# A change to a kernel

A Trainium2 kernel in Tile. Each change is traced through the code before it is run; then its result is given, and at the end why.

## The inputs

From the reference program:

~~~python
kernel_name = 'mk_conv_seq_d4_conv_nhwc256_5b2b37'
~~~

The reference program's inputs, by name, type and shape:

~~~text
x: float32 [4, 64, 256, 256]
L0_conv_z: float32 [1, 256, 33]
L0_conv_Xw1: float32 [33, 64]
L0_conv_Xb1: float32 [64]
L0_conv_Xw2: float32 [64, 64]
L0_conv_Xb2: float32 [64]
L0_conv_Xw3: float32 [64, 64]
L0_conv_Xb3: float32 [64]
L0_conv_Xwo: float32 [64, 64]
L0_conv_Xfreq: float32 [1, 64]
L0_conv_Yw1: float32 [33, 64]
L0_conv_Yb1: float32 [64]
L0_conv_Yw2: float32 [64, 64]
L0_conv_Yb2: float32 [64]
L0_conv_Yw3: float32 [64, 64]
L0_conv_Yb3: float32 [64]
L0_conv_Ywo: float32 [64, 64]
L0_conv_Yfreq: float32 [1, 64]
L0_conv_bias: float32 [64]
L1_conv_v: float32 [2, 1, 1, 256, 256]
L1_conv_conv_w: float32 [2, 64, 64]
L1_conv_tau: float32 [2, 1, 1, 256, 256]
L2_conv_z: float32 [1, 256, 33]
L2_conv_Xw1: float32 [33, 64]
L2_conv_Xb1: float32 [64]
L2_conv_Xw2: float32 [64, 64]
L2_conv_Xb2: float32 [64]
L2_conv_Xw3: float32 [64, 64]
L2_conv_Xb3: float32 [64]
L2_conv_Xwo: float32 [64, 64]
L2_conv_Xfreq: float32 [1, 64]
L2_conv_Yw1: float32 [33, 64]
L2_conv_Yb1: float32 [64]
L2_conv_Yw2: float32 [64, 64]
L2_conv_Yb2: float32 [64]
L2_conv_Yw3: float32 [64, 64]
L2_conv_Yb3: float32 [64]
L2_conv_Ywo: float32 [64, 64]
L2_conv_Yfreq: float32 [1, 64]
L2_conv_bias: float32 [64]
L3_conv_z: float32 [1, 256, 33]
L3_conv_Xw1: float32 [33, 64]
L3_conv_Xb1: float32 [64]
L3_conv_Xw2: float32 [64, 64]
L3_conv_Xb2: float32 [64]
L3_conv_Xw3: float32 [64, 64]
L3_conv_Xb3: float32 [64]
L3_conv_Xwo: float32 [64, 64]
L3_conv_Xfreq: float32 [1, 64]
L3_conv_Yw1: float32 [33, 64]
L3_conv_Yb1: float32 [64]
L3_conv_Yw2: float32 [64, 64]
L3_conv_Yb2: float32 [64]
L3_conv_Yw3: float32 [64, 64]
L3_conv_Yb3: float32 [64]
L3_conv_Ywo: float32 [64, 64]
L3_conv_Yfreq: float32 [1, 64]
L3_conv_bias: float32 [64]
~~~

## The kernel

This version passes the check below.

~~~python
import math
from contextlib import ExitStack
import numpy as np
import concourse.bass as bass
import concourse.tile as tile
from concourse import mybir
from concourse._compat import with_exitstack
F32 = mybir.dt.float32
AF = mybir.ActivationFunctionType
ALU = mybir.AluOpType
PSUM = bass.MemoryType.PSUM
DRAM = bass.MemoryType.DRAM
P = 128
B, C, N = 4, 64, 256
ROW = 64
BLOCKS = N // ROW
HALF = N // 2
EMB, ORDER = 33, 64
CONV = ("L0_conv_", "L2_conv_", "L3_conv_")
NL = len(CONV)
PERIOD = N + ROW
ITEMS = 3
SPAN = ITEMS * PERIOD
REPEATS = 12
SHARED = 16
COPIES = 2 * REPEATS * ITEMS
FIRST = 4
APART = 10
GROUPS = 2
NB = B // GROUPS
CI = 4 // NB
M = CI * NB
PAD = 128
ROUNDS = C // CI
HALVES = 2 * ROUNDS
STEPS = C
FULL = 2
A_PIECES = 2 * BLOCKS + 2
C_PIECES = 4 * BLOCKS + 2
AHEAD = 3
SHRINK = (1, 2, 3, 5, 6, 10, 11, 12, 14, 15)
SHRINK_FIRST = (8, 9, 10, 11, 12, 13, 14, 15, 16, 17)
W = 2 * N
PAIR = 2 * 2 * ROUNDS * NB * W + NB * W
IMAGES = (GROUPS, NB, ROUNDS, CI, BLOCKS, ROW, N)
TO_ROUNDS = (0, 2, 1, 5, 3, 4, 6)
INV_2PI = float(np.float32(1.0 / (2.0 * math.pi)))
ROUND = 12582912.0
C1 = 6.28125
C2 = float(np.float32(round((2.0 * math.pi - C1) * 2**21) / 2**21))
C3 = float(np.float32(2.0 * math.pi - C1 - C2))
PI = float(np.nextafter(np.float32(math.pi), np.float32(0.0)))
@with_exitstack
def conv_haar_kernel(
    ctx: ExitStack, tc: tile.TileContext, x, zT, w1, wbd, cols, wo, decay, wo_first, decay_first, bias, forward, inverse, pack, v, tau, per_level, v_rows, out
):
    nc = tc.nc
    ctx.enter_context(tc.manual_schedule())
    const = ctx.enter_context(tc.tile_pool(name="const", bufs=1))
    dram = ctx.enter_context(tc.tile_pool(name="dram", bufs=1, space=DRAM))
    def coefficients(name):
        return dram.tile([CI, STEPS // 2, PAIR], F32, tag=name, name=name)
    coef = [coefficients(f"coef{g}") for g in range(GROUPS)]
    mixed = [coefficients(f"mixed{g}") for g in range(GROUPS)]
    unshrunk = coefficients("unshrunk")
    thresholds = dram.tile([STEPS, 2, SHARED, 2 * W + PAD], F32, tag="thresholds", name="thresholds")
    filt = [dram.tile([ROUNDS, 2, REPEATS, ITEMS, PERIOD], F32, tag=f"filt{l}", name=f"filt{l}") for l in range(NL)]
    def pool(name, bufs, stack=ctx, **kw):
        return stack.enter_context(tc.tile_pool(name=name, bufs=bufs, reuse_waits="tile", **kw))
    ac = pool("ac", 2)
    acps = pool("acps", 4, space=PSUM)
    def big(tag, name, bufs):
        return ac.tile([P, 2 * M, N], F32, tag=tag, name=name, bufs=bufs)
    def blocks(images):
        return images.rearrange("p (i k) j -> p i k j", i=2)
    rings = [acps]
    asked = [0]
    def banks(name):
        ring = rings[asked[0] % len(rings)]
        asked[0] += 1
        return [ring.tile([P, 2, N], F32, tag="ps", name=f"{name}_{r}") for r in range(2)]
    def load_x(t):
        grp, r = divmod(t, ROUNDS)
        xs = big("in", f"x_{t}", 3)
        n = CI if grp == 0 else 2 * M
        for k in range(0, 2 * M, n):
            at = x[grp, r, :, k * N : (k + n) * N]
            nc.sync.dma_start(xs[:, k : k + n].rearrange("p n k -> p (n k)"), at)
        return xs
    def load_toeplitz(l, t):
        both = ac.tile([P, SPAN - ROW], F32, tag="toep", name=f"toep{l}_{t}", bufs=4)
        for r in range(2):
            for g in range(2):
                start = filt[l].offset + ((t % ROUNDS * 2 + r) * REPEATS + g) * SPAN - g * ROW // 2
                src = bass.AP(filt[l].tensor, start, [[SPAN - 4, 8], [SPAN - 1, 4], [1, SPAN - ROW]])
                at = r * ROW + g * ROW // 2
                nc.sync.dma_start(both[at : at + ROW // 2], src)
        return both
    early = ctx.enter_context(ExitStack())
    mp = early.enter_context(tc.tile_pool(name="mlp", bufs=1))
    mps = early.enter_context(tc.tile_pool(name="mlp_ps", bufs=2, space=PSUM))
    rings += [acps, pool("wide", 2, early, space=PSUM)]
    def constant(name, src, shape):
        t = mp.tile(shape, F32, tag=name, name=f"{name}_sb")
        nc.sync.dma_start(t, src)
        return t
    z_sb = constant("z", zT, [EMB, NL, N])
    w1_sb = constant("w1", w1, [EMB, NL, P])
    cols_sb = constant("cols", cols, [P, NL, 4])
    wbd_sb = [constant("wbd0", wbd[:, 0], [P, 2, P])]
    wo_first_sb = constant("wo_first", wo_first, [P, FIRST, COPIES])
    decay_first_sb = constant("decay_first", decay_first, [COPIES, FIRST, N])
    decay_sb = constant("decay", decay, [HALVES, ITEMS, N])
    wo_sb = constant("wo", wo, [P, NL, ITEMS, HALVES])
    def network(ls):
        n = len(ls)
        halves = 2 if ls == [0] else 1
        width = N // halves
        st = {}
        def part(name, c):
            return mp.tile([P, n, width], F32, tag=f"{name}{n}_{c}", name=f"{name}{ls[0]}_{c}", bufs=1)
        def columns(c):
            return slice(c * width, (c + 1) * width)
        def product(d, c):
            ps = st["ps", c] = mps.tile([P, n, width], F32, tag="ps", name=f"mlp_ps{ls[0]}{d}{c}")
            for e, l in enumerate(ls):
                if d == 0:
                    w, data = w1_sb[:, l, :], z_sb[:, l, columns(c)]
                else:
                    w, data = wbd_sb[l][:, d - 1, :], st["h"][:, e, columns(c)]
                nc.tensor.matmul(ps[:, e, :], w, data, start=True, stop=True)
        def shift(d, c):
            u, k, ps = part("u", c), part("k", c), st["ps", c]
            for e, l in enumerate(ls):
                nc.vector.tensor_scalar(
                    u[:, e, :], ps[:, e, :], cols_sb[:, l, d : d + 1], cols_sb[:, l, 3:4], ALU.add, ALU.mult
                )
            st["u", c], st["k", c] = u, k
        def reduce(step, c):
            u, k = st["u", c], st["k", c]
            if step == 0:
                nc.vector.tensor_scalar(k, u, INV_2PI, ROUND, ALU.mult, ALU.add)
            elif step == 1:
                nc.vector.tensor_scalar(k, k, ROUND, None, ALU.subtract)
            elif step < 5:
                nc.vector.scalar_tensor_tensor(u, k, -(C1, C2, C3)[step - 2], u, ALU.mult, ALU.add)
            else:
                nc.vector.tensor_scalar(u, u, PI, -PI, ALU.min, ALU.max)
        def sine(c):
            if c == 0:
                st["next"] = mp.tile([P, n, N], F32, tag=f"h{n}", name=f"h{ls[0]}", bufs=2)
            nc.scalar.activation(st["next"][:, :, columns(c)], st["u", c], AF.Sin)
            if c == halves - 1:
                st["h"] = st["next"]
        def repeated(r):
            ps = mps.tile([COPIES, N], F32, tag="ps", name=f"mlp_first{r}")
            nc.tensor.matmul(ps, wo_first_sb[:, r], st["h"][:, 0], start=True, stop=True)
            t = repeats[r]
            nc.vector.tensor_tensor(t[:, :N], ps, decay_first_sb[:, r], ALU.mult)
            nc.sync.dma_start(filt[0][r].rearrange("h c k e -> (h c k) e"), t)
        def last(e, k):
            l = ls[e]
            if k == 0:
                filters[l] = mp.tile([HALVES, ITEMS, PERIOD], F32, tag=f"padded{l}", name=f"padded{l}")
                nc.vector.memset(filters[l], 0.0)
            ps = st[l, k] = mps.tile([HALVES, N], F32, tag="ps", name=f"mlp_out{l}_{k}")
            nc.tensor.matmul(ps, wo_sb[:, l, k], st["h"][:, e, :], start=True, stop=True)
        def decayed(e, k):
            l = ls[e]
            nc.vector.tensor_tensor(filters[l][:, k, :N], st[l, k], decay_sb[:, k], ALU.mult)
        pieces = []
        for d in range(3):
            for c in range(halves):
                pieces += [lambda d=d, c=c: product(d, c), lambda d=d, c=c: shift(d, c)]
                pieces += [lambda k=k, c=c: reduce(k, c) for k in range(6)] + [lambda c=c: sine(c)]
        if ls == [0]:
            pieces += [lambda r=r: repeated(r) for r in range(2)]
            pieces += [lambda r=r: first_toep.append(load_toeplitz(0, r)) for r in range(2)]
            pieces += [lambda r=r: repeated(r) for r in range(2, FIRST)]
        ends = [(f, e, k) for e in range(n) for k in range(ITEMS) for f in (last, decayed)]
        return pieces + [lambda f=f, e=e, k=k: f(e, k) for f, e, k in ends]
    filters = {}
    first_toep = []
    repeats = [mp.tile([COPIES, PERIOD], F32, tag=f"first{r}", name=f"first{r}") for r in range(FIRST)]
    for t in repeats:
        nc.gpsimd.memset(t, 0.0)
    def spread(l, begin, end, parts):
        def put(copies):
            at = slice(2 * begin, 2 * end)
            src = filters[l][at].rearrange("p k e -> p (k e)").unsqueeze(1)
            to = filt[l].rearrange("t h c k e -> (t h) c (k e)")[at, copies]
            nc.sync.dma_start(to, src.to_broadcast([2 * (end - begin), copies.stop - copies.start, SPAN]))
        n = REPEATS // parts
        return [lambda c=c: put(slice(c * n, (c + 1) * n)) for c in range(parts)]
    first_x = [load_x(0)]
    forward_sb = const.tile([P, ROW], F32, tag="forward", name="forward_sb")
    nc.sync.dma_start(forward_sb, forward)
    inverse_sb = const.tile([P, ROW], F32, tag="inverse", name="inverse_sb")
    nc.sync.dma_start(inverse_sb, inverse)
    bias_sb = const.tile([P, NL * C], F32, tag="bias", name="bias_sb")
    nc.sync.dma_start(bias_sb, bias.partition_broadcast(P))
    for p in network([0]):
        p()
    def half(r):
        return slice(r * ROW, (r + 1) * ROW)
    def merged(one, other):
        both = [((k + 0.5) / len(of), p) for of in (one, other) for k, p in enumerate(of)]
        return [p for _, p in sorted(both, key=lambda x: x[0])]
    rest = []
    rest.append(lambda: wbd_sb.extend(constant(f"wbd{l}", wbd[:, l], [P, 2, P]) for l in (1, 2)))
    for p in network([1, 2]):
        rest += [lambda: None, p]
    for copy in spread(1, 0, ROUNDS, REPEATS // 2) + spread(2, 0, ROUNDS, REPEATS // 2):
        rest += [lambda: None] * (2 * APART - 4) + [copy]
    tau_sb = mp.tile([P, 2, W], F32, tag="tau", name="tau_sb")
    per_level_sb = mp.tile([P, N], F32, tag="per_level", name="per_level_sb")
    def load_thresholds():
        nc.sync.dma_start(per_level_sb, per_level.partition_broadcast(P))
        nc.sync.dma_start(tau_sb.rearrange("p i w -> p (i w)"), tau)
    def scale_thresholds():
        rows = tau_sb.rearrange("p i (h k) -> p (i h) k", k=N)
        nc.vector.tensor_tensor(rows, rows, per_level_sb.unsqueeze(1).to_broadcast([P, 4, N]), ALU.mult)
    def put_thresholds(copies):
        n = copies.stop - copies.start
        of = tau_sb.rearrange("p i w -> p (i w)").unsqueeze(1).to_broadcast([P, n, 2 * W])
        nc.sync.dma_start(thresholds.rearrange("s r c w -> (s r) c w")[:, copies, : 2 * W], of)
    puts = [lambda n=n: put_thresholds(slice(n, n + 1)) for n in range(SHARED)]
    rest = merged(rest, [lambda: None] * 2 + [load_thresholds, lambda: None, scale_thresholds] + puts)
    TILES = [(r, c) for r in range(2) for c in range(2)]
    def toeplitz(ps, data, t, j):
        for k in range(BLOCKS):
            for r, c in TILES:
                nc.tensor.matmul(
                    ps[r][half(c), j % 2, k * ROW :],
                    data[half(r), c, k, bass.ts(j, ROW)],
                    t(r, c)[:, : N - k * ROW],
                    start=k == 0,
                    stop=k == BLOCKS - 1,
                    tile_position=(r * ROW, c * ROW),
                )
    def haar(ps, pairs, matrix):
        for r, c in TILES:
            nc.tensor.matmul(
                ps[r][half(c)].rearrange("p h k -> p (h k)"),
                matrix[half(r)],
                pairs(r, c).rearrange("p h k -> p (h k)"),
                start=True,
                stop=True,
                tile_position=(r * ROW, c * ROW),
            )
    def filters_x(toep):
        return lambda r, c: toep[half(r), c * PERIOD : c * PERIOD + N]
    def filters_y(toep):
        return lambda r, c: toep[half(r), CI * PERIOD :]
    def forward_free(src, dst, name):
        cur, half = src, HALF
        whole = dst.rearrange("p n (k q) -> p n k q", k=BLOCKS)
        to = dst.rearrange("p n (k q) -> p (n k) q", k=BLOCKS)
        while half > 0:
            sums = nxt = None
            if half > 1:
                nxt = ac.tile([P, 2 * M, half], F32, tag=f"h{half}", name=f"{name}{half}", bufs=1)
                sums = nxt
            else:
                sums = whole[:, :, 0:1, 0]
            if half < BLOCKS:
                pair = cur.rearrange("p n (t q) -> p n t q", q=2)
                diffs = whole[:, :, half : 2 * half, 0]
            else:
                m = half // BLOCKS
                pair = cur.rearrange("p n (k t q) -> p (n k) t q", k=BLOCKS, q=2)
                diffs = to[:, :, m : 2 * m]
                sums = sums.rearrange("p n (k t) -> p (n k) t", k=BLOCKS)
            even, odd = pair[:, :, :, 0], pair[:, :, :, 1]
            nc.gpsimd.tensor_tensor(diffs, even, odd, ALU.subtract)
            yield
            nc.gpsimd.tensor_tensor(sums, even, odd, ALU.add)
            yield
            cur = nxt
            half //= 2
    def diffs(src, half):
        if half < BLOCKS:
            return src.rearrange("p n (k q) -> p n k q", k=BLOCKS)[:, :, half : 2 * half, 0]
        m = half // BLOCKS
        return src.rearrange("p n (k q) -> p (n k) q", k=BLOCKS)[:, :, m : 2 * m]
    def scales(src, power=1.0):
        half = 2
        while half < N:
            nc.scalar.mul(diffs(src, half), diffs(src, half), half**power)
            yield
            half *= 2
    def inverse_free(src, dst, name, engine, level):
        blocks = src.rearrange("p n (k q) -> p n k q", k=BLOCKS)
        cur, half = blocks[:, :, 0:1, 0], 1
        while half < N:
            o = dst
            if half < HALF:
                o = level(2 * half)
            d = diffs(src, half)
            if half < BLOCKS:
                s, pair = cur, o.rearrange("p n (t q) -> p n t q", q=2)
            else:
                s = cur.rearrange("p n (k t) -> p (n k) t", k=BLOCKS)
                pair = o.rearrange("p n (k t q) -> p (n k) t q", k=BLOCKS, q=2)
            for q, op in ((0, ALU.add), (1, ALU.subtract)):
                to = pair[:, :, :, q]
                if engine is nc.gpsimd:
                    engine.tensor_tensor(to, s, d, op)
                else:
                    engine.scalar_tensor_tensor(to, d, float(half * (1 - 2 * q)), s, ALU.mult, ALU.add)
                yield
            cur = o
            half *= 2
    waiting = []
    def later(op):
        waiting.append(op)
    def flush():
        ops = list(waiting)
        waiting.clear()
        for op in ops:
            op()
    def run(ops, count):
        for _ in range(count):
            next(ops, None)
    def all_rows(grp_tile, r, images, joined):
        parts = images.rearrange("(m q) (h n) k -> q m h (n k)", q=2, h=2)
        n = NB * W
        pairs = []
        for q in range(2):
            for h in (slice(0, 2),) if joined else (slice(0, 1), slice(1, 2)):
                at = grp_tile.offset + ((h.start * 2 + q) * ROUNDS + r) * n
                rows = [[PAIR, P // 2], [2 * ROUNDS * n, h.stop - h.start], [1, n]]
                pairs.append((bass.AP(grp_tile.tensor, at, rows), parts[q][:, h]))
        return pairs
    def phase_a():
        total = GROUPS * ROUNDS
        st = [dict() for _ in range(total)]
        def filters(t):
            if t < total:
                st[t]["toep"] = first_toep[t] if t < len(first_toep) else load_toeplitz(0, t)
        def load(t):
            if t < total:
                st[t]["x"] = first_x[t] if t < len(first_x) else load_x(t)
        def rows(t, j):
            s = st[t]
            if j == 0:
                s["y"] = big("t0", f"ay_{t}", 2)
            if j % 2 == 0:
                s["ps"] = banks(f"a1ps{j}_{t}")
            toeplitz(s["ps"], blocks(s["x"]), filters_x(s["toep"]), j)
            if j % 2:
                for r, ps in enumerate(s["ps"]):
                    y = blocks(s["y"])[:, r, j - 1 : j + 1]
                    later(lambda y=y, ps=ps: nc.scalar.copy(y, ps))
        def columns(t, j):
            s = st[t]
            if j == 0:
                s["x1"] = big("m0", f"x1_{t}", 2)
            if j % 2 == 0:
                s["ps2"] = banks(f"a2ps{j}_{t}")
            toeplitz(s["ps2"], blocks(s["y"]), filters_y(s["toep"]), j)
            if j % 2:
                for e, ps in enumerate(s["ps2"]):
                    later(lambda e=e, ps=ps: residual(t, e, j, ps))
            if j == BLOCKS - 1:
                s["fw"] = big("m1", f"fw_{t}", 2)
                s["ops"] = forward_free(s["x1"], s["fw"], f"f{t}_")
        def residual(t, e, j, ps):
            s = st[t]
            c = t % ROUNDS * CI + e
            to, old = (blocks(s[name])[:, e, j - 1 : j + 1] for name in ("x1", "x"))
            nc.vector.scalar_tensor_tensor(to, old, bias_sb[:, c : c + 1], ps, ALU.mult, ALU.add)
        def product(t, bp):
            s = st[t]
            if bp == 0:
                s["f"] = big("out", f"f_{t}", 2)
            two = banks(f"a3ps{bp}_{t}")
            fw = blocks(s["fw"])
            haar(two, lambda r, c: fw[half(r), c, 2 * bp : 2 * bp + 2], forward_sb)
            for b, ps in enumerate(two):
                f = s["f"][:, 4 * bp + 2 * b : 4 * bp + 2 * b + 2]
                copy = nc.scalar.copy if bp else nc.vector.tensor_copy
                later(lambda f=f, ps=ps, copy=copy: copy(f, ps))
        def store(t):
            for to, f in all_rows(coef[t // ROUNDS], t % ROUNDS, st[t]["f"], t >= ROUNDS):
                nc.sync.dma_start(to, f)
            st[t].clear()
        middle = BLOCKS + 2
        def piece(t, j):
            flush()
            if t == 0 and j == 0:
                filters(0)
                filters(1)
                load(0)
                load(1)
            if j == 1 and t < 2:
                copies[t]()
            if j == 2:
                filters(t + 2)
            if j < middle and 1 < t:
                run(st[t - 2]["ops"], 3 if j < BLOCKS else 2)
            if j < BLOCKS:
                if t < total:
                    rows(t, j)
            elif j < middle:
                if 2 < t:
                    product(t - 3, j - BLOCKS)
            elif 0 < t <= total:
                columns(t - 1, j - middle)
            if j == middle + 1 and t > 2:
                store(t - 3)
            if j == A_PIECES - 1:
                load(t + 2)
        copies = spread(0, FIRST, ROUNDS, 2)
        pieces = [lambda t=t, j=j: piece(t, j) for t in range(total) for j in range(A_PIECES)]
        last = [lambda: [piece(total, j) for j in range(BLOCKS + 1)]]
        last += [lambda j=j: piece(total, j) for j in range(BLOCKS + 1, A_PIECES)]
        last += [lambda bp=bp: (flush(), product(total - 2, bp)) for bp in range(2)]
        t = total - 1
        end = [lambda: (flush(), run(st[t]["ops"], 16), store(t - 1))]
        end += [lambda bp=bp: (flush(), product(t, bp)) for bp in range(2)]
        end.append(lambda: (flush(), store(t)))
        return pieces, last, end
    def phase_b(grp):
        units = 2 * STEPS
        mixers = []
        def raw(u):
            return grp == GROUPS - 1 and u % 2 == 1 and FULL <= u // 2 < STEPS
        st = [dict() for _ in range(STEPS)]
        un = [dict() for _ in range(units)]
        pieces = []
        def step_of(ap, s, images):
            n = NB * W
            at = ap.offset + s // 2 * PAIR + s % 2 * P // CI * n
            rows = bass.AP(ap.tensor, at, [[n, P // CI], [STEPS // 2 * PAIR, CI], [1, n]])
            return rows, images.rearrange("p b w -> p (b w)")
        def load_f(s):
            if s >= STEPS:
                return
            d = st[s]
            d["f"] = bp.tile([P, NB, W], F32, tag="ft", name=f"ft_{grp}_{s}", bufs=4)
            rows, f = step_of(coef[grp], s, d["f"])
            nc.sync.dma_start(f, rows)
        def load_v(s):
            if s >= STEPS:
                return
            d = st[s]
            d["v"], d["tau"] = [], []
            def fetch(first, count, tag):
                t = bp.tile([P, 2, count, W], F32, tag=tag, name=f"{tag}_{grp}_{first}_{s}", bufs=3)
                at = slice(first * W, (first + count) * W)
                nc.sync.dma_start(t[:, 0].rearrange("p i w -> p (i w)"), v[s, :, at])
                of = thresholds[s].rearrange("r c w -> (r c) w")[:, at].unsqueeze(1).to_broadcast([2 * SHARED, C // SHARED, count * W])
                nc.sync.dma_start(t[:, 1].rearrange("p i w -> p (i w)"), of)
                d["v"] += [t[:, 0, i] for i in range(count)]
                d["tau"] += [t[:, 1, i] for i in range(count)]
            fetch(0, 2 if grp < GROUPS - 1 else 1, "v")
            if grp == GROUPS - 1 and not raw(2 * s + 1):
                fetch(1, 1, "raw")
        def four(name, at, b, tag, bufs):
            tiles = [st[s][name] for s in range(2)]
            tiles.append(bp.tile([P, NB, W], F32, tag=tag, name=f"spare_{name}_{grp}_{b}", bufs=bufs))
            return [t[at, b, bass.ts(h, N)] for t in tiles for h in range(2)]
        def join(image):
            a, b, c, d, t, u = four("f", half(image), image, "m", 3)
            op = nc.vector.tensor_tensor
            op(t, a, b, ALU.add)
            op(b, a, b, ALU.subtract)
            op(u, c, d, ALU.add)
            op(d, c, d, ALU.subtract)
            nc.vector.tensor_scalar(c, b, math.sqrt(2.0), None, ALU.mult)
            nc.vector.tensor_scalar(d, d, math.sqrt(2.0), None, ALU.mult)
            op(a, t, u, ALU.add)
            op(b, t, u, ALU.subtract)
        def part():
            a, b, c, d, t, u = four("g", half(0), slice(0, NB), "x", 2)
            op = nc.vector.tensor_tensor
            yield op(t, a, b, ALU.add)
            yield op(b, a, b, ALU.subtract)
            yield nc.vector.tensor_scalar(u, c, math.sqrt(2.0), None, ALU.mult)
            yield op(a, t, u, ALU.add)
            yield nc.vector.tensor_scalar(d, d, math.sqrt(2.0), None, ALU.mult)
            yield op(c, b, d, ALU.add)
            yield op(d, b, d, ALU.subtract)
            yield op(b, t, u, ALU.subtract)
        parted = part()
        def mix(u):
            s, i = divmod(u, 2)
            un[u]["f4"] = bps.tile([P, NB, W], F32, tag="f4", name=f"f4_{grp}_{u}", bufs=1)
            for b in range(NB):
                for r in range(2):
                    q = r ^ b
                    nc.tensor.matmul(
                        un[u]["f4"][half(q), b, :],
                        mixers[0][half(r), bass.ts(i, C)],
                        st[s]["f"][half(r), b],
                        start=True,
                        stop=True,
                        tile_position=(r * ROW, q * ROW),
                    )
        def both(u, name):
            return st[u // 2][name][u % 2].unsqueeze(1).to_broadcast([P, NB, W])
        def multiply(u):
            if raw(u):
                t = st[u // 2]["raw"] = bp.tile([P, NB, W], F32, tag="raw", name=f"raw_{grp}_{u}", bufs=3)
                nc.vector.tensor_copy(t, un[u]["f4"])
                return
            un[u]["x"] = bp.tile([P, NB, W], F32, tag="x", name=f"x_{grp}_{u}", bufs=2)
            nc.vector.tensor_tensor(un[u]["x"], un[u]["f4"], both(u, "v"), ALU.mult)
        def sign(u):
            if raw(u):
                return
            un[u]["m"] = bp.tile([P, NB, W], F32, tag="m", name=f"m_{grp}_{u}", bufs=3)
            nc.scalar.activation(un[u]["m"], un[u]["x"], AF.Sign)
        def magnitude(u):
            if raw(u):
                return
            if grp == GROUPS - 1:
                un[u]["a"] = un[u]["x"]
            else:
                un[u]["a"] = bps.tile([P, NB, W], F32, tag="a", name=f"a_{grp}_{u}", bufs=1)
            nc.scalar.activation(un[u]["a"], un[u]["x"], AF.Abs)
        def less(u):
            if raw(u):
                return
            nc.vector.tensor_tensor(un[u]["a"], un[u]["a"], both(u, "tau"), ALU.subtract)
        def threshold(u):
            if raw(u):
                return
            nc.vector.scalar_tensor_tensor(un[u]["m"], un[u]["a"], 0.0, un[u]["m"], ALU.max, ALU.mult)
        def exchange(s):
            st[s]["other"] = bp.tile([P, W], F32, tag="other", name=f"other_{grp}_{s}", bufs=2)
            for q in range(2):
                nc.scalar.copy(st[s]["other"][half(q)], st[s]["f"][half(1 - q), 1])
        def add(u):
            s, i = divmod(u, 2)
            if raw(u):
                un[u].clear()
                return
            m = un[u]["m"]
            if i:
                nc.gpsimd.tensor_tensor(st[s]["g"], st[s]["g"], m, ALU.add)
            else:
                g = st[s]["g"] = bp.tile([P, NB, W], F32, tag="gt", name=f"gt_{grp}_{s}", bufs=3)
                nc.gpsimd.tensor_tensor(g[:, 0], m[:, 0], st[s]["f"][:, 0], ALU.add)
                nc.gpsimd.tensor_tensor(g[:, 1], m[:, 1], st[s]["other"], ALU.add)
            un[u].clear()
        def store(s):
            to, g = step_of(mixed[grp], s, st[s]["g"])
            nc.sync.dma_start(to, g)
            st[s].clear()
        def store_raw(s):
            if s < FULL:
                t = st[s]["raw"] = bp.tile([P, NB, W], F32, tag="raw", name=f"none_{grp}_{s}", bufs=3)
                nc.gpsimd.memset(t, 0.0)
            to, g = step_of(unshrunk, s, st[s]["raw"])
            nc.sync.dma_start(to, g)
        def piece(u, j):
            s, i = divmod(u, 2)
            if j == 0:
                if u < units:
                    multiply(u)
                if 0 < u <= units and grp == GROUPS - 1:
                    less(u - 1)
                if 1 < u <= units + 1:
                    add(u - 2)
                if i == 0 and s > 3 and not raw(2 * s - 3):
                    store(s - 2)
                if i and raw(2 * s - 1):
                    store(s - 1)
            elif j == 1:
                if 0 < u <= units and grp < GROUPS - 1:
                    less(u - 1)
                if u + 1 < units and grp < GROUPS - 1:
                    mix(u + 1)
                if u < units:
                    sign(u)
                if i and s < STEPS and grp == GROUPS - 1:
                    store_raw(s)
                if 0 < u <= units:
                    threshold(u - 1)
                if i == 0 and s > 0:
                    load_v(s + 2)
                    if grp < GROUPS - 1:
                        load_f(s + 3)
            else:
                if u + 1 < units and grp == GROUPS - 1:
                    mix(u + 1)
                if i and s > 0 and grp == GROUPS - 1:
                    load_f(s + 3)
                if u < units:
                    magnitude(u)
                if i == 0 and s < STEPS:
                    exchange(s)
            at = 3 * (u - 6) + j - 2
            if 0 <= at < 4:
                run(parted, 2)
            if at == 3:
                store(0)
                store(1)
        def start():
            mixers.append(bp.tile([P, P], F32, tag="mix", name=f"mix_{grp}", bufs=1))
            nc.sync.dma_start(mixers[0], pack)
            for s in range(4):
                load_f(s)
            for s in range(3):
                load_v(s)
        pieces += [start] + [lambda: None] * 10 + [lambda: [join(b) for b in range(NB)], lambda: mix(0)]
        for u in range(units + 2):
            for j in range(3):
                pieces.append(lambda u=u, j=j: piece(u, j))
        pieces.append(lambda: piece(units + 2, 0))
        return pieces
    def phase_c():
        total = GROUPS * ROUNDS
        alone = total - ROUNDS
        stores = []
        st = [dict() for _ in range(total)]
        def load(t, k=slice(0, 4)):
            if t >= total:
                return
            if t < 2:
                g = bp.tile([P, 2, 2, W], F32, tag="v", name=f"g_{t}", bufs=3)
                st[t]["g"] = g.rearrange("p i k w -> p (i k w)").rearrange("p (n k) -> p n k", k=N)
            elif k.start == 0:
                st[t]["g"] = big("in", f"g_{t}", 3)
                st[t]["scales"] = scales(st[t]["g"])
            for rows, g in all_rows(mixed[t // ROUNDS], t % ROUNDS, st[t]["g"], False)[k]:
                nc.sync.dma_start(g, rows)
        def load_raw(t):
            if alone <= t < total:
                r = st[t]["raw"] = late["sb"].tile([P, 2 * M, N], F32, tag="raw", name=f"raw_{t}", bufs=2)
                for rows, to in all_rows(unshrunk, t % ROUNDS, r, False):
                    nc.sync.dma_start(to, rows)
        def load_rows():
            late["rows"] = late["sb"].tile([P, 2, 2, W], F32, tag="rows", name="rows")
            for r in range(2):
                nc.sync.dma_start(late["rows"][half(r)].rearrange("p k s w -> p (k s w)"), v_rows)
        def scale_rows():
            for k in range(2):
                for op in scales(late["rows"][:, k].rearrange("p s (h k) -> p (s h) k", h=2), (1.0, 0.5)[k]):
                    pass
        def shrink(t, k, order):
            if not alone <= t < total:
                return
            s = st[t]
            def split(name, h):
                return s[name].rearrange("p (s b h) k -> p s b (h k)", s=2, b=NB)[:, h]
            def rows(k, h):
                return late["rows"][:, k, h].unsqueeze(1).to_broadcast([P, NB, W])
            h, op = divmod(order.index(k), 5) if k in order else (0, -1)
            if op == 0:
                if h == 0:
                    s["shrunk"] = late["sb"].tile([P, 2 * M, N], F32, tag="shrunk", name=f"shrunk_{t}", bufs=2)
                s["x"] = late["ps"].tile([P, NB, W], F32, tag="x", name=f"x_{t}_{h}")
                nc.vector.tensor_tensor(s["x"], split("raw", h), rows(0, h), ALU.mult)
            elif op == 1:
                nc.scalar.activation(split("shrunk", h), s["x"], AF.Sign)
            elif op == 2:
                nc.scalar.activation(s["x"], s["x"], AF.Abs)
            elif op == 3:
                nc.vector.tensor_tensor(s["x"], s["x"], rows(1, h), ALU.subtract)
            elif op == 4:
                to = split("shrunk", h)
                nc.vector.scalar_tensor_tensor(to, s["x"], 0.0, to, ALU.max, ALU.mult)
        def scaled(t, count):
            if count and 1 < t < total:
                run(st[t]["scales"], count)
        def filters(t, l):
            if t < total:
                st[t]["toep", l] = load_toeplitz(l, t)
        def levels(t):
            if t >= 2:
                return lambda n: ac.tile([P, 2 * M, n], F32, tag=f"h{n}", name=f"i{t}_{n}", bufs=1)
            images = dict(n=2 * M)
            most, rest = (bp.tile([P, NB, W], F32, tag=tag, name=f"i{t}_{tag}", bufs=n) for tag, n in (("m", 3), ("x", 2)))
            most, rest = (k.rearrange("p b w -> p (b w)") for k in (most, rest))
            cut = lambda k, at, n: k[:, at : at + 2 * M * n].rearrange("p (n k) -> p n k", **images)
            return lambda n: cut(most, 0, n) if n == HALF else cut(rest, 2 * M * (n - 2), n)
        def sums(t):
            if t < total:
                s = st[t]
                if t >= alone:
                    for h in range(2):
                        to, of = (s[k].rearrange("p (s n) k -> p s (n k)", s=2)[:, h] for k in ("g", "shrunk"))
                        nc.gpsimd.tensor_tensor(to, to, of, ALU.add)
                s["ci"] = big("t1", f"ci_{t}", 2)
                s["ops"] = inverse_free(s["g"], s["ci"], f"i{t}_", nc.vector if t < 2 else nc.gpsimd, levels(t))
        def step(t, count):
            if t < total:
                run(st[t]["ops"], count)
        def product(t, h):
            if t >= total:
                return
            s = st[t]
            if h == 0:
                s["y"] = big("m1", f"z_{t}", 2)
            two = banks(f"c0ps{h}_{t}")
            ci = s["ci"].rearrange("p (s b h) k -> p s b h k", s=2, b=2)
            haar(two, lambda r, c: ci[half(r), h, c], inverse_sb)
            for e, ps in enumerate(two):
                z = blocks(s["y"])[:, e, 2 * h : 2 * h + 2]
                copy = nc.vector.tensor_copy if e and t >= alone else nc.scalar.copy
                later(lambda z=z, ps=ps, copy=copy: copy(z, ps))
        def rows(t, l, j):
            s = st[t]
            if j == 0:
                s["half", l] = big("t0", f"ch{l}_{t}", 2)
            if j % 2 == 0:
                s["ps", l] = banks(f"c{l}r{j}_{t}")
            toeplitz(s["ps", l], blocks(s["y"]), filters_x(s["toep", l]), j)
            if j % 2:
                for r, ps in enumerate(s["ps", l]):
                    y = blocks(s["half", l])[:, r, j - 1 : j + 1]
                    later(lambda y=y, ps=ps: nc.scalar.copy(y, ps))
        def columns(t, l, j):
            s = st[t]
            if j == 0:
                s["new"] = big("out", f"o_{t}", 2) if l == 2 else big("m0", f"cy_{t}", 2)
            if j % 2 == 0:
                s["ps", l] = banks(f"c{l}c{j}_{t}")
            toeplitz(s["ps", l], blocks(s["half", l]), filters_y(s["toep", l]), j)
            if j % 2:
                new, old = blocks(s["new"]), blocks(s["y"])
                for e, ps in enumerate(s["ps", l]):
                    later(lambda e=e, ps=ps: residual(t, l, e, j, new, old, ps))
            if j == BLOCKS - 1:
                s["y"] = s["new"]
        def residual(t, l, e, j, new, old, ps):
            at = l * C + t % ROUNDS * CI + e
            to, of = new[:, e, j - 1 : j + 1], old[:, e, j - 1 : j + 1]
            nc.vector.scalar_tensor_tensor(to, of, bias_sb[:, at : at + 1], ps, ALU.mult, ALU.add)
            if l == 2 and t == total - 1:
                nc.sync.dma_start(blocks(out[t // ROUNDS, t % ROUNDS])[:, e, j - 1 : j + 1], to)
        def store(t):
            if t < total - 1:
                n = 2 * CI if t < alone else CI
                for k in range(0, 2 * M, n):
                    stores.append(lambda k=k, y=st[t]["y"]: nc.sync.dma_start(out[t // ROUNDS, t % ROUNDS][:, k : k + n], y[:, k : k + n]))
            st[t].clear()
            for put in stores[: len(stores) if t >= alone else 1]:
                put()
            del stores[: len(stores) if t >= alone else 1]
        R1, C2, R2, C1 = 0, BLOCKS + 1, 2 * BLOCKS + 1, 3 * BLOCKS + 2
        def piece(t, j):
            flush()
            if j == 0:
                sums(t + 2)
            if t >= alone - AHEAD:
                if j == 1:
                    load(t + 3)
            elif t == 0:
                pass
            elif j in (1, 3, 5, 7):
                load(t + 3, slice(j // 2, j // 2 + 1))
            if stores and j == C2 + BLOCKS + 3:
                stores.pop(0)()
            if j == 2:
                filters(t + 1, 1)
            if j == C2 + BLOCKS + 1 and t > 1:
                store(t - 2)
            if j == R2 + BLOCKS:
                filters(t, 2)
            first = t == alone - AHEAD
            if t >= alone - AHEAD:
                if j == 0 and first:
                    load_rows()
                if j == 3 and first:
                    load_raw(alone)
                if j == 7 and first:
                    scale_rows()
                if j == (2 * BLOCKS + 1 if first else BLOCKS + 1):
                    load_raw(t + AHEAD + 1)
                shrink(t + AHEAD, j, SHRINK_FIRST if first else SHRINK)
            if R1 <= j < R1 + BLOCKS:
                if t < total:
                    rows(t, 1, j - R1)
            elif C2 <= j < C2 + BLOCKS:
                if 1 < t:
                    columns(t - 2, 2, j - C2)
            elif R2 <= j < R2 + BLOCKS:
                if 0 < t <= total:
                    rows(t - 1, 2, j - R2)
            elif j >= C1:
                if t < total:
                    columns(t, 1, j - C1)
            else:
                product(t + 1, int(j > BLOCKS))
            if t == 0:
                scaled(3, 2 * (2 * BLOCKS <= j < C1))
                scaled(2, int(j > 0))
            else:
                scaled(t + 3, {11: 3, 12: 2, 15: 1, 16: 1}.get(j, 0))
            if j > 0:
                step(t + 2, 1)
        def start():
            load(0)
            load(1)
            filters(0, 1)
            sums(0)
            sums(1)
        before = [start] + [lambda t=t: step(t, 1) for t in range(2) for _ in range(16)]
        before += [lambda t=t: load(t) for t in (2, 3)]
        haar_first = [lambda h=h: (flush(), product(0, h)) for h in range(2)]
        pieces = [lambda t=t, j=j: piece(t, j) for t in range(total + 2) for j in range(C_PIECES)]
        pieces.append(lambda: (flush(), store(total - 1)))
        return before, haar_first, pieces
    def beside(main, side, lead, tail, weights=(1,)):
        weights = [weights[k % len(weights)] for k in range(len(main))]
        all_of = sum(weights[lead : len(main) - tail])
        done = 0
        for k, p in enumerate(main):
            p()
            want = len(side) * sum(weights[lead : k + 1]) // max(1, all_of)
            for q in side[done:want]:
                q()
            done = max(done, want)
    late = {}
    (a, a_last, a_end), (c_before, c_first, c) = phase_a(), phase_c()
    cut_a, cut_c = (ROUNDS + 2) * A_PIECES + BLOCKS + 4, (ROUNDS - AHEAD) * C_PIECES
    beside(a[:cut_a], rest, 2, 3 * A_PIECES)
    early.close()
    rings[:] = [acps]
    during = ctx.enter_context(ExitStack())
    bp = pool("b", 2, during)
    bps = pool("bps", 2, during, space=PSUM)
    beside(a[cut_a : -2 * A_PIECES], phase_b(0), 2, 0)
    a = a[-2 * A_PIECES :]
    c_start, c_sums, c_loads = c_before[0], c_before[1:-2], c_before[-2:]
    half_way = len(c_sums) // 2
    beside([c_start] + a[:A_PIECES], [], 0, 0)
    beside([c_loads[0]] + a[A_PIECES:], c_sums[:half_way], 1, 0)
    mid = 3 * BLOCKS + 2
    beside(a_last[:1] + c_loads[1:] + a_last[1:] + c_first + a_end[:1], c_sums[half_way:], 2, 3)
    during.close()
    bp = pool("b2", 2, during)
    rings[:] = [acps, acps, pool("wide2", 2, space=PSUM)]
    bps = pool("bps2", 2, during, space=PSUM)
    main = c[:BLOCKS] + c[mid:C_PIECES] + a_end[1:] + c[BLOCKS:mid] + c[C_PIECES:cut_c]
    beside(main, phase_b(1), len(a_end) - 1 + 2 * BLOCKS, 0)
    during.close()
    late["sb"] = pool("late", 1)
    late["ps"] = pool("late_ps", 1, space=PSUM)
    beside(c[cut_c:], [], 0, 0)
def _haar(n):
    m = np.eye(n)
    length = n
    while length > 1:
        e, o = m[:length:2].copy(), m[1:length:2].copy()
        m[: length // 2] = (e + o) * math.sqrt(0.5)
        m[length // 2 : length] = (e - o) * math.sqrt(0.5)
        length //= 2
    return m
def _order():
    at = np.zeros((BLOCKS, ROW), np.int64)
    for k in range(BLOCKS):
        at[k, 0] = k
        for q in range(1, ROW):
            m = 1 << (q.bit_length() - 1)
            at[k, q] = (BLOCKS - 1 + k) * m + q
    return at.reshape(-1)
def _decay():
    t = np.linspace(0.0, 1.0, N, dtype=np.float32)[None, :]
    deltas = np.linspace(math.log(0.01) / 1.5, math.log(0.01) / 0.3, C, dtype=np.float32)[:, None]
    d = np.exp(-t * np.abs(deltas)).astype(np.float32)
    return np.concatenate([d, d / np.float32(2 * N)], axis=0)
def _blocks(a, b):
    m = np.zeros((2 * ORDER, 2 * ORDER), np.float32)
    m[:ORDER, :ORDER] = a
    m[ORDER:, ORDER:] = b
    return m
def kernel(**inputs):
    import concourse.bacc as bacc
    from concourse.bass_utils import run_bass_kernel_spmd
    a = {k: np.asarray(v) for k, v in inputs.items()}
    f = np.ascontiguousarray
    order = _order()
    full = _haar(N)
    w = np.abs(full).max(axis=1)
    def padded(rows):
        return f(np.concatenate([rows, np.zeros((*rows.shape[:-1], PAD), np.float32)], axis=-1))
    def ordered(name):
        return a[f"L1_conv_{name}"].reshape(2, N, N)[:, order][:, :, order]
    def by_block(name):
        return ordered(name)[1].reshape(BLOCKS, ROW, N).transpose(1, 0, 2).reshape(ROW, BLOCKS * N)
    def by_row(name):
        m = ordered(name)
        m = m.reshape(2, 2, 2, ROW // 2, 2, N).transpose(3, 1, 4, 0, 2, 5)
        return m.reshape(STEPS, 2, 2, W)
    signs = np.sign(full)[order][:ROW, :ROW]
    signs[0] = 1.0
    scaled = signs * w[order][:ROW, None] / math.sqrt(N)
    signs = signs * w[order][:ROW, None] / math.sqrt(N)
    pack = a["L1_conv_conv_w"].transpose(2, 0, 1).reshape(C, P)
    filters = [[[r * CI, r * CI + 1, C + r * CI + h] for h in range(2)] for r in range(ROUNDS)]
    filters = np.array(filters).reshape(HALVES, ITEMS)
    first = np.repeat(filters.reshape(ROUNDS, 2, 1, ITEMS)[:FIRST], REPEATS, axis=2).reshape(FIRST, COPIES)
    wo = [_blocks(a[p + "Xwo"], a[p + "Ywo"]) for p in CONV]
    arrays = {
        "x": padded(a["x"].reshape(IMAGES).transpose(TO_ROUNDS).reshape(GROUPS, ROUNDS, P, 2 * M * N)),
        "zT": f(np.stack([a[p + "z"].reshape(N, EMB).T for p in CONV], axis=1)),
        "w1": f(np.stack([np.concatenate([a[p + "Xw1"], a[p + "Yw1"]], axis=1) for p in CONV], axis=1)),
        "wbd": f(
            np.stack(
                [np.stack([_blocks(a[p + "X" + w], a[p + "Y" + w]) for w in ("w2", "w3")], axis=1) for p in CONV],
                axis=1,
            )
        ),
        "cols": f(
            np.stack(
                [
                    np.stack(
                        [np.concatenate([a[p + s + n].reshape(-1) for s in "XY"]) for n in ("b1", "b2", "b3", "freq")],
                        axis=1,
                    )
                    for p in CONV
                ],
                axis=1,
            )
        ),
        "wo": f(np.stack([w[:, filters.T] for w in wo], axis=1)),
        "decay": f(_decay()[filters]),
        "wo_first": f(np.stack([wo[0][:, c] for c in first], axis=1)),
        "decay_first": f(np.stack([_decay()[c] for c in first], axis=1)),
        "bias": f(np.concatenate([a[p + "bias"] for p in CONV])),
        "forward": f(np.concatenate([signs.T, signs.T[:, np.arange(ROW) ^ 1]]).astype(np.float32)),
        "inverse": f(np.concatenate([scaled] * 2).astype(np.float32)),
        "pack": f(np.concatenate([pack, pack])),
        "v": padded(np.repeat(by_row("v")[:, :, None], C, axis=2).reshape(STEPS, P, 2 * W)),
        "tau": f(by_row("tau").reshape(P, 2 * W)),
        "per_level": f((1.0 / (w[order] * math.sqrt(N))).astype(np.float32)),
        "v_rows": f(np.stack([by_block("v"), by_block("tau")], axis=1)),
    }
    nc = bacc.Bacc("TRN2", target_bir_lowering=False, num_devices=1)
    args = [
        nc.dram_tensor(f"in_{n}", m.shape, mybir.dt.from_np(m.dtype), kind="ExternalInput").ap()
        for n, m in arrays.items()
    ]
    args.append(nc.dram_tensor("out", (GROUPS, ROUNDS, P, CI * BLOCKS, N), F32, kind="ExternalOutput").ap())
    with tile.TileContext(nc) as tc:
        conv_haar_kernel(tc, *args)
    r = run_bass_kernel_spmd(nc, [{f"in_{n}": m for n, m in arrays.items()}], core_ids=[0])
    out = np.asarray(r.results[0]["out"]).reshape([IMAGES[k] for k in TO_ROUNDS])
    return f(out.transpose(np.argsort(TO_ROUNDS)).reshape(B, C, N, N))
~~~

## The check

Each version is built for the chip and then run in the instruction-level simulator with its race detector on. The run must end, and the outputs must be finite and agree with the reference within bounds. A version can fail by a data race, a semaphore race, a deadlock, NaN or inf, wrong values, a read of memory that it has not written, or a refusal by the build. The simulator fills memory that was never written with NaN and refuses most reads of bytes that still belong to an earlier tile. Tile gives a tile its slot at its first write; tiles of one tag take their slots in the order in which the code first writes them, while other ready work may be reordered; a deadlock over slots is found when the kernel is built.

## Change 1, to the kernel above

~~~diff
--- before.py
+++ after.py
@@ -39,6 +39,7 @@
 C_PIECES = 4 * BLOCKS + 2
 AHEAD = 3
 SHRINK = (1, 2, 3, 5, 6, 10, 11, 12, 14, 15)
+FILLERS = ((10, 4), (8, 26))
 SHRINK_FIRST = (8, 9, 10, 11, 12, 13, 14, 15, 16, 17)
 W = 2 * N
 PAIR = 2 * 2 * ROUNDS * NB * W + NB * W
@@ -484,10 +485,24 @@
             yield op(d, b, d, ALU.subtract)
             yield op(b, t, u, ALU.subtract)
         parted = part()
+        def idle(ps, b, count):
+            for _ in range(count):
+                for r in range(2):
+                    q = r ^ b
+                    nc.tensor.matmul(
+                        ps[half(q), :P],
+                        mixers[0][half(r), :C],
+                        mixers[0][half(r)],
+                        start=True,
+                        stop=True,
+                        tile_position=(r * ROW, q * ROW),
+                    )
         def mix(u):
             s, i = divmod(u, 2)
             un[u]["f4"] = bps.tile([P, NB, W], F32, tag="f4", name=f"f4_{grp}_{u}", bufs=1)
             for b in range(NB):
+                if u == 0:
+                    idle(un[u]["f4"][:, b], b, FILLERS[grp][b])
                 for r in range(2):
                     q = r ^ b
                     nc.tensor.matmul(
~~~

### Trace

1. The diff, hunk by hunk.
- Hunk 1 adds `FILLERS = ((10, 4), (8, 26))`, indexed `[grp][b]`. It touches no memory.
- Hunk 2, first part, adds `idle(ps, b, count)` in `phase_b`: `count` pairs of TensorE matmuls that read `mixers[0]` (SBUF, tag "mix", [128, 128] fp32) and write `ps[half(q), :P]` with `start=True, stop=True` at tile position `(r * ROW, q * ROW)`.
- Hunk 2, second part, calls `idle` in `mix` for `u == 0` only, on `un[0]["f4"][:, b]` (PSUM, tag "f4", bufs=1, pool "bps" or "bps2"). No new tile, tag or explicit semaphore.

2. Constants and counts. `NB = 4 // 2 = 2`, `W = 512`, `C = 64`, `ROW = 64`. `grp` is 0 or 1 and `b` is 0 or 1, so all four entries of `FILLERS` are reachable and none is out of range. Group 0 gains 2×10 matmuls for b=0 and 2×4 for b=1. Group 1 gains 2×8 and 2×26. `half` in `idle` resolves to the kernel-level function `slice(r * ROW, (r + 1) * ROW)`, the same one `mix` uses.

3. Shapes. `f4` is [128, 2, 512] fp32, so 2 KiB per `b`: b=0 is bank A and b=1 is bank B. `f4[:, b]` is [128, 512], and `ps[half(q), :P]` is [64, 128], which is 512 bytes inside one bank. The stationary operand `mixers[0][half(r), :C]` is [K=64, M=64]. The moving operand `mixers[0][half(r)]` is [K=64, N=128]. The product is [64, 128], equal to the output slice. `:C` equals `bass.ts(0, C)`, the weights that the real `mix(0)` uses with `i = 0`.

4. Legality. Both inputs are fp32 in SBUF and the output is fp32 in PSUM. The Trainium skill, "TensorE: Matmul & The Clock Gate", states that the tile row must equal the start partition of both operands and the tile column must equal the output's start partition. For b=0: r=0 has operands at 0, output at 0, tile (0,0); r=1 has 64, 64, tile (64,64). For b=1: r=0, q=1 has operands at 0, output at 64, tile (0,64); r=1, q=0 has operands at 64, output at 0, tile (64,0). All four match. One tile serving as both operands means two reads of SBUF and no write.

5. Is `mixers[0]` written before `idle` reads it? `start` runs `mixers.append(bp.tile([P, P] ...))` and `nc.sync.dma_start(mixers[0], pack)`. `pack` is `np.concatenate([pack, pack])` of a [64, 128] array, so the DMA fills all 128 partitions × 128 columns. The order `[start] + [lambda: None] * 10 + [join..., lambda: mix(0)]` traces `start` first. The real matmul of `mix(0)` reads columns 0:64 only, while `idle` reads 0:128. The single DMA covers both ranges, and Tile records the read-after-write on that tile. The products of finite weights are finite.

6. Does filler data survive into the result? After `idle`, the real matmul writes `un[u]["f4"][half(q), b, :]`, 64 partitions × 512 columns, with `start=True`. The Trainium skill, "PSUM — Partial Sum Buffer", states that a first matmul clears the written-bits of its bank on the quadrants it writes and overwrites its output. Its partitions and bank equal those of the filler with the same r, and columns 0:512 include 0:128. The same page states that matmuls start and complete in program order, so the real write lands last. For b=0, r=0 rewrites partitions 0-63 of bank A and r=1 rewrites 64-127. Every filler byte is replaced.

7. Do the b=1 fillers disturb the finished b=0 result? They write bank B only, and the zero region of a first matmul is the bank that holds its output. Bank A keeps data and bits. Every matmul into `f4` is a group of its own (`start=True, stop=True`), so no open accumulation in `f4` exists to be broken. While `f4` is live, the `toeplitz` groups accumulate in "acps" or "wide2" tiles, which are other banks.

8. Row-tile conflicts inside `f4`. The PSUM page warns that TensorE writes from different row tiles into one bank × quadrant collide, and queue order does not separate them. The sequence for b=0 is r0→(A, quadrants 0-1), r1→(A, 2-3), repeated 10 times, then the real r0→(A, 0-1) and r1→(A, 2-3). Each bank × quadrant sees one row tile throughout. For b=1, r0→(B, 2-3) and r1→(B, 0-1), in the first trip, the middle trips and trip 26 alike, and again in the real pair. Since `idle` computes `q = r ^ b` exactly as `mix` does, no quadrant changes row tile.

9. Neighbours on TensorE across tiles. Before the first filler come `toeplitz` or `haar` matmuls of phase a or c into ring banks, which are live tiles of other pools. Were the `f4` banks written earlier by another row tile? For group 0 they belonged to the closed `early` pools, and for group 1 to pools closed by `during.close()`. The first write into `f4` carries Tile's wait on the earlier owner. That first write is now the filler r=0 at bank A, partitions 0-63. It has the same tile, bank, quadrants and tile position as the former first write, at the same point of the trace. Each later first touch (A 2-3, B 2-3, B 0-1) likewise mirrors its real counterpart. How the waits attach at pool reuse is not in the printed lines.

10. Readers and slot order. `multiply(0)` reads `un[0]["f4"]` whole on VectorE. `raw(0)` is false because `u % 2 == 0`. Tile makes that read wait on the tile's writers, so no VectorE read overlaps a filler in either bank. `mix(1)` takes the single "f4" slot after `multiply(0)`, in `piece(0, 1)` for group 0 and `piece(0, 2)` for group 1, unchanged. The order of first writes in tag "f4" remains u = 0, 1, …, 127.

11. Deadlock? The fillers wait on the `pack` DMA and on the `f4` slot. The real matmuls that follow already wait on both, plus on `join`'s writes to `st[0]["f"]`. The fillers' waits are a subset, and they sit directly before those matmuls in the queue, so no new edge can form a cycle. The b=1 fillers sit between the real b=0 pair and the real b=1 pair and need nothing further. PSUM and SBUF totals are the same as before.

12. Weighing. No fault was found in shapes, tile positions, written bytes, written-bits or slot order. The riskiest new access is the repeated filler write into `f4` from two row tiles within one bank. The line `q = r ^ b` in `idle` closes it by pinning each row tile to the quadrants of its real matmul, and `start=True` on `un[u]["f4"][half(q), b, :]` removes the filler values. The residual risk is a builder objection to overwritten, unread PSUM writes or to the waits at pool reuse, neither visible in the printed lines. The forecast is that the version passes with unchanged outputs.

Verdict before the run: it passes the check (chance of passing: 92 in 100).

### Result

The version passed the check.

## Why change 1 passed

A near version failed with a data race:

~~~text
PsumBankConflict: PSUM bank conflict (core 0): PE WRITE(f4_0_0_7402) and the earlier PE WRITE(f4_0_0_7402) both use PSUM bank 4, partitions 0-31, and nothing orders them: the earlier instruction is PE instruction #4818 and engine PE is only synchronized with PE instructions through #4769. PSUM collision: two Tensor Engine matmuls from different row tiles (stationary operands at SBUF partitions 0 and 64, tiling mode 64x64) write the same PSUM bank quadrant (partitions 0-63 and 0-63) without ordering. The PE array runs different row tiles of one tiling mode concurrently; on trn2 this is NRT error 1004 (PSUM_COLLISION) at 4 or more fp32 columns per matmul and silently wrong sums at 1-2 columns. [cut]
~~~

From that version to this one:

~~~diff
--- before.py
+++ after.py
@@ -486,16 +486,16 @@
             yield op(b, t, u, ALU.subtract)
         parted = part()
-        def idle(ps, count):
+        def idle(ps, b, count):
             for _ in range(count):
                 for r in range(2):
-                    for q in range(2):
-                        nc.tensor.matmul(
-                            ps[half(q), :P],
-                            mixers[0][half(r), :C],
-                            mixers[0][half(r)],
-                            start=True,
-                            stop=True,
-                            tile_position=(r * ROW, q * ROW),
-                        )
+                    q = r ^ b
+                    nc.tensor.matmul(
+                        ps[half(q), :P],
+                        mixers[0][half(r), :C],
+                        mixers[0][half(r)],
+                        start=True,
+                        stop=True,
+                        tile_position=(r * ROW, q * ROW),
+                    )
         def mix(u):
             s, i = divmod(u, 2)
@@ -503,5 +503,5 @@
             for b in range(NB):
                 if u == 0:
-                    idle(un[u]["f4"][:, b], FILLERS[grp][b])
+                    idle(un[u]["f4"][:, b], b, FILLERS[grp][b])
                 for r in range(2):
                     q = r ^ b
~~~

The riskiest place is the filler writes into one bank of `f4` from two row tiles. The Trainium skill, "PSUM — Partial Sum Buffer", states that different row tiles may not write one bank × quadrant at once and that software must order them. The message gives the same rule.

The near version's inner `for q in range(2)` sent both r=0 and r=1 to both partition halves of `f4[:, b]`. The message names `f4_0_0_7402`, stationary operands at SBUF partitions 0 and 64, and outputs on partitions 0-63 both times. That is likely the filler at tile (0,0) against the filler at tile (64,0), for b=0 of group 0.

Here `q = r ^ b` gives each half of a bank one row tile: for b=0, r=0→0-63 and r=1→64-127, and for b=1 the reverse. The real matmuls of `mix` use the same line, so the mapping also holds between filler and real write. Passing `b` into `idle` makes that possible.

The filler values vanish because each real matmul has `start=True` and writes all 512 columns of the same partitions, covering the fillers' 128. No accumulation is open in `f4`. A run on the chip: not run.

The trace in hindsight. Step 8 decided it: it followed each bank × quadrant of `f4` through filler and real pairs and found one row tile on each, the property that the near version lacked. The pass settles two open doubts for the build and the simulator: no objection arose to overwritten, unread PSUM writes, and none to the waits at pool reuse. Step 9 rested on lines that are not printed, as it said. Its assignment of the `f4` banks to the closed pools does follow from the printed lines: "acps" keeps four of the eight banks throughout, and the closed pools held the other four.

To carry over. When matmuls with `tile_position` are added to a PSUM tile, list the row tile for every bank × quadrant across old and new matmuls of one tiling mode, and check that each has one row tile unless a wait or an explicit drain separates them. For throwaway writes, also check that a later `start=True` matmul covers the same partitions and columns.
